# A change to a kernel

A Trainium2 kernel in Tile for eight cores. Each change is traced through the code before it is run; then its result is given, and at the end why.

## The reference

~~~python
import numpy as np
import jax
import jax.numpy as jnp
def _softmax(x, axis=-1):
    return jax.nn.softmax(x, axis=axis)
def _gelu(x):
    return jax.nn.gelu(x, approximate=True)
def _silu(x):
    return jax.nn.silu(x)
def _sigmoid(x):
    return jax.nn.sigmoid(x)
def _layernorm(x, axis=-1, eps=1e-05):
    m = jnp.mean(x, axis=axis, keepdims=True)
    v = jnp.var(x, axis=axis, keepdims=True)
    return (x - m) / jnp.sqrt(v + eps)
def _scatter_add(tgt, idx, src, axis=0):
    return tgt.at[idx].add(src)
def _segment_sum(src, seg, n):
    return jax.ops.segment_sum(src, seg, n)
kernel_name = 'mk_rec_standalone_d1_rec_r8_cd14e1'
def setup_float32(seed: int=0):
    np.random.seed(seed)
    _w = jnp.asarray
    def _rec_inputs():
        import jax
        import jax.numpy as jnp
        _rk = jax.random.key(0)
        r_F = -7.10856e-05 + 0.999911 * jax.random.normal(jax.random.fold_in(_rk, 1), (2048, 64, 128), jnp.float32)
        return r_F
    r_F = _rec_inputs()
    def _L0_rec_setup():
        import jax, jax.numpy as jnp
        import numpy as np
        B, NF, D = (1024, 64, 128)
        key = jax.random.key(0)
        k1, k2, k3, k4 = jax.random.split(key, 4)
        F = jax.random.normal(k1, (B, NF, D), dtype=jnp.float32)
        W = jax.random.normal(k2, (NF, NF, D), dtype=jnp.float32) * 0.05
        K_w = jax.random.normal(k3, (D, D), dtype=jnp.float32) * (1.0 / np.sqrt(D))
        Q_w = jax.random.normal(k4, (D, D), dtype=jnp.float32) * (1.0 / np.sqrt(D))
        return {'F': F, 'W': W, 'K_w': K_w, 'Q_w': Q_w}
    _L0_rec_all = _L0_rec_setup()
    _L0_rec_in = {k: v for k, v in _L0_rec_all.items() if k in ('W', 'K_w', 'Q_w')}
    del _L0_rec_all
    return {'r_F': r_F, 'L0_rec_W': _L0_rec_in['W'], 'L0_rec_K_w': _L0_rec_in['K_w'], 'L0_rec_Q_w': _L0_rec_in['Q_w']}
def reference_float32(r_F, L0_rec_W, L0_rec_K_w, L0_rec_Q_w):
    import jax
    import jax.numpy as jnp
    def _L0_rec_ref(F, W, K_w, Q_w):
        import jax, jax.numpy as jnp
        import numpy as np
        B, NF, D = (1024, 64, 128)
        Kf = jnp.einsum('bjd,ed->bje', F, K_w)
        S = jnp.einsum('bid,bjd->bij', F, Kf)
        out = jnp.einsum('bij,ijd->bid', S, W)
        out = out + jnp.einsum('bid,ed->bie', F, Q_w)
        return out
    y = _L0_rec_ref(r_F, L0_rec_W, L0_rec_K_w, L0_rec_Q_w)
    return y
_drawn_inputs = setup_float32
def setup_float32(seed=0):
    import zlib
    import numpy as np
    out = dict(_drawn_inputs(seed))
    spreads = {}
    factors = {}
    for name, (base, spread) in spreads.items():
        noise = np.random.default_rng([zlib.crc32(name.encode()), seed]).standard_normal(out[name].shape)
        drawn = base * np.exp(spread * noise) if base else spread * noise
        out[name] = jnp.asarray(drawn.astype(out[name].dtype))
    for name, factor in factors.items():
        out[name] = (out[name] * factor).astype(out[name].dtype)
    return out
def setup_inputs():
    return {k: jnp.asarray(v).astype(jnp.bfloat16) for k, v in setup_float32(0).items()}
def reference(**inputs):
    out = reference_float32(**{k: v.astype(jnp.float32) for k, v in inputs.items()})
    return jax.tree.map(lambda v: v.astype(jnp.bfloat16), out)
~~~

## The kernel

This version passes the check below.

~~~python
import contextlib
import numpy as np
from concourse import mybir
import concourse.bass as bass
from concourse.kernels.custom_comms.operand import get_peer_info
from concourse.libnrt import PhysicalAddress
from concourse.replica_groups import logical_to_physical_core_id
from concourse.masks import make_identity
BF = mybir.dt.bfloat16
F32 = mybir.dt.float32
ET = mybir.EngineType
NF, D = 64, 128
ROUNDS = [16, 16, 16] + [32] * 7
NE = 6
NR = len(ROUNDS)
STARTS = np.cumsum([0] + ROUNDS)[:-1].tolist()
EARLY = sum(ROUNDS[:NE])
LATE = sum(ROUNDS[NE:])
RU = 6
FBUFS = 3
UNITS = [(r, slice(t, t + 8)) for r, nb in enumerate(ROUNDS) for t in range(0, nb // 2, 8)]
def pieces(r, ts):
    return [slice(0, 4), slice(4, 8)] if r < 3 else [ts]
def input_shard_spec():
    return {}
def diag(ap, step, n):
    l = [list(x) for x in ap.ap]
    return bass.AP(ap.tensor, ap.offset, l[:2] + [[step, n]] + l[2:])
def rank_pa(arm, rank):
    logical = arm.logical - arm.logical % 8 + rank
    phys = logical_to_physical_core_id(logical, arm.node_id_4)
    return PhysicalAddress.from_phys(phys, node_id=arm.node_id_4)
def batch0(rank, r):
    if r < NE:
        return 8 * STARTS[r] + rank * ROUNDS[r]
    return 8 * EARLY + 7 * (STARTS[r] - EARLY) + (rank - 1) * ROUNDS[r]
def rows(x, b0, nb):
    return x[b0:b0 + nb].rearrange("b (h t) d -> (b h) t d", t=nb // 2)
def kernel(tc, ins, outs):
    nc = tc.nc
    F, W, Kw, Qw = ins["r_F"], ins["L0_rec_W"], ins["L0_rec_K_w"], ins["L0_rec_Q_w"]
    out = outs[0]
    with contextlib.ExitStack() as es:
        E = es.enter_context
        const = E(tc.sbuf_pool(name="const", bufs=1))
        opool = E(tc.sbuf_pool(name="opool", bufs=1))
        work = E(tc.sbuf_pool(name="work", bufs=1))
        loads = E(tc.sbuf_pool(name="loads", bufs=1))
        rpool = E(tc.sbuf_pool(name="rpool", bufs=1))
        psum = E(tc.psum_pool(name="psum", bufs=1))
        osb = [opool.tile([128, nb // 2, D], BF, name=f"o{r}") for r, nb in enumerate(ROUNDS)]
        recv = [rpool.tile([128, 7, 8, D], BF, name=f"recv{k}") for k in range(RU)]
        wt = [const.tile([128, 16, D], BF, name=f"wt{k}") for k in range(2)]
        wsh = [const.tile([128, 2, D], BF, name=f"wsh{k}") for k in range(2)]
        ksb = const.tile([128, D], BF, name="ksb")
        qsb = const.tile([128, D], BF, name="qsb")
        qT = const.tile([128, D], BF, name="qT")
        ident = const.tile([128, 128], BF, name="ident")
        warm = const.tile([128, 512], BF, name="warm")
        scr = const.tile([128, 8], BF, name="scr")
        fts = {}
        def f_tile(r):
            T = ROUNDS[r] // 2
            bufs = 3 if T == 8 else FBUFS
            fts[r] = loads.tile([128, T, D], BF, name=f"f{T}", tag=f"f{T}", bufs=bufs)
        n_first = sum(1 for nb in ROUNDS[:NE] if nb == 16)
        for r in range(NE):
            f_tile(r)
        pid = nc.scalar.partition_id()
        lsem = {r: tc.alloc_semaphore(f"ld{r}") for r in range(NE, NR)}
        def load_f(r):
            f_tile(r)
            n = ROUNDS[r]
            with tc.tile_critical(name=f"load{r}", done={(lsem[r], 16): [fts[r]]}):
                nc.scalar.dma_start(
                    out=fts[r][:], in_=rows(F[bass.ds(pid * n + batch0(0, r), n)], 0, n),
                    cond=(pid != 0), cond_hint=True).then_inc(lsem[r], 16)
        E(tc.manual_schedule())
        NU = len(UNITS)
        NC = NU - RU
        NP = sum(len(pieces(*u)) for u in UNITS)
        cc = E(tc.collective(replica_groups=[list(range(8))], shared_outs=[x[:] for x in recv] + [x[:] for x in wt],
                             sems=NP + NC + 3, alternate_barrier_sems=True))
        it = iter(cc.sems)
        rs = [[next(it) for _ in pieces(*u)] for u in UNITS]
        cs = [next(it) for _ in range(NC)]
        wsem = [next(it) for _ in range(2)]
        done = next(it)
        make_identity(nc, ident[:])
        nc.vector.memset(warm[:], 0.0)
        nc.gpsimd.dma_start(out=ksb[:], in_=Kw[:, :])
        nc.scalar.copy(scr[:], warm[:, 0:8])
        st = {nb: [const.tile([128, 32, 128], BF, name=f"st{nb}_{k}") for k in range(2)] for nb in (16, 32)}
        nc.vector.memset(st[16][0][:], 0.0)
        nc.gpsimd.memset(st[16][1][:], 0.0)
        for arm in tc.SwitchCoreId([ET.SP], n=128):
            me = arm.logical % 8
            nc.sync.dma_start(out=fts[0][:], in_=rows(F, batch0(me, 0), 16))
            for k in range(2):
                for h in range(2):
                    i0 = h * 32 + (me // 2) * 8 + k * 4 + (me % 2) * 2
                    last_shard = nc.sync.dma_start(out=wsh[k][h * 64:h * 64 + 64],
                                                   in_=W[i0:i0 + 2].rearrange("i j d -> j i d"))
            nc.sync.dma_start(out=qsb[:], in_=Qw[:, :])
            nc.sync.dma_start(out=fts[1][:], in_=rows(F, batch0(me, 1), ROUNDS[1]))
            for r in (2, 3):
                ld = nc.sync.dma_start(out=fts[r][:], in_=rows(F, batch0(me, r), ROUNDS[r]))
                tc.add_manual_dep(ld.ins, last_shard.ins.name, mybir.DependencyInfo(
                    mybir.DependencyClass.Sync, mybir.DependencyReason.DATA))
        for k in range(2):
            inc = cc.remote_dma_broadcast_einops(wt[k][:].rearrange("p (r u) d -> p r (u d)", r=8),
                                                 wsh[k][:].rearrange("p u d -> p (u d)"),
                                                 remote_sem=wsem[k], repeat="R p f -> S p R f")
            cc.wait_inc(wsem[k], inc, acquire=[wt[k][:]])
        nc.gpsimd.memset(st[32][0][:], 0.0)
        def evac(e, o, i):
            return nc.vector.tensor_copy(o, i) if e == 0 else nc.scalar.copy(o, i)
        pw = psum.tile([128, 512], F32, name="pw", tag="o1")
        def filler(n):
            for _ in range(n):
                nc.tensor.matmul(pw[:, 0:128], warm[:, 0:128], warm[:, 0:128], start=True, stop=True)
        ctx, left = {}, {}
        def begin(r):
            nb = ROUNDS[r]
            c = dict(nb=nb, T=nb // 2, nih=128 // nb, A=64 // nb, g={})
            c["ft"] = work.tile([128, nb, 64], BF, name="ft", tag="ft", bufs=3)
            c["ftc"] = c["ft"][:].rearrange("d b i -> d (b i)")
            c["ftf"] = c["ft"][:].rearrange("d b (h t) -> d (b h) t", t=c["T"])
            c["S"] = st[nb][sum(1 for x in ROUNDS[:r] if x == nb) % 2]
            ctx[r] = c
        def TR(r, k):
            c = ctx[r]
            if r == 0:
                for h in range(2):
                    p = psum.tile([128, 4, 128], BF, name="pft", tag=f"{('ft', 's')[h]}{k}")
                    for t in range(2):
                        nc.tensor.transpose(p[:, t, :], fts[r][:, k * 4 + h * 2 + t, :], ident[:])
                    t0 = k * 4 + h * 2
                    evac(h, c["ftf"][:, :, t0:t0 + 2].rearrange("d p t -> d t p"), p[:, 0:2])
                return
            p = psum.tile([128, 4, 128], BF, name="pft", tag=f"ft{k % 2}")
            for t in range(4):
                nc.tensor.transpose(p[:, t, :], fts[r][:, k * 4 + t, :], ident[:])
            evac(k % 2, c["ftf"][:, :, k * 4:k * 4 + 4].rearrange("d p t -> d t p"), p[:])
        def G(r, ch):
            c = ctx[r]
            pg = psum.tile([128, 512], F32, name="pg", tag=f"g{ch % 2}")
            nc.tensor.matmul(pg[:], ksb[:], c["ftc"][:, ch * 512:(ch + 1) * 512], start=True, stop=True)
            c["g"][ch] = work.tile([128, 512], BF, name="g", tag=f"g{ch % 2}", bufs=2)
            n = 256 if r == 0 else 512
            for h in range(512 // n):
                evac((ch + h) % 2 if r else h, c["g"][ch][:, h * n:(h + 1) * n], pg[:, h * n:(h + 1) * n])
        def SS(r, ch):
            c = ctx[r]
            A, T, nih, e, g = c["A"], c["T"], c["nih"], ch % 2, c["g"][ch]
            ps = psum.tile([128, 4, 128], F32, name="ps", tag=f"s{e}")
            for q in range(4):
                b = ch * 512 + q * 128
                nc.tensor.matmul(ps[:, q, :], c["ftc"][:, b:b + 128], g[:, q * 128:q * 128 + 128],
                                 start=(q == 0), stop=(q == 3))
            n = T // (2 if r == 0 else 1)
            for t0 in range(0, T, n):
                for bp in range(2):
                    for ihp in range(2):
                        hs = slice(ihp * 64, ihp * 64 + 64)
                        c0 = bp * 64 + ihp * 32
                        src = ps[bp * 64:bp * 64 + 64, :, c0:c0 + 32].rearrange(
                            "p q (a t) -> p q a t", a=A)[:, :, :, t0:t0 + n]
                        b0 = ch * 8 + bp
                        base = c["S"][hs, t0 * A:(t0 + n) * A:A].rearrange("p t (b h) -> p h b t", h=nih)[
                            :, ihp * A, b0:ch * 8 + 8:2]
                        evac(e, diag(base, 128 + 1, A), src)
        def O(r, k):
            c = ctx[r]
            A, T, S = c["A"], c["T"], c["S"]
            po = psum.tile([128, 4, 128], F32, name="po", tag=f"o{k % 2}")
            for t in range(4):
                for a in range(A):
                    x = a * T + k * 4 + t
                    nc.tensor.matmul(po[:, t, :], S[:, (k * 4 + t) * A + a, :], wt[(x >> 2) & 1][:, (x >> 3) * 4 + (x & 3), :], start=(t == 0 and a == 0), stop=False)
            for t in range(4):
                nc.tensor.matmul(po[:, t, :], c["ftf"][:, :, k * 4 + t], qT[:], start=False, stop=(t == 3))
            n = 2 if (r, k) == (0, 0) else 4
            for h in range(4 // n):
                left[r] = evac((k + h) % 2, osb[r][:, k * 4 + h * n:k * 4 + h * n + n, :], po[:, h * n:h * n + n])
        def C(r):
            return ROUNDS[r] // 8
        def run(items):
            for x in items:
                x[0](*x[1:])
        def load(r):
            if NE <= r < NR:
                load_f(r)
        def load_next():
            for arm in tc.SwitchCoreId([ET.SP], n=128):
                me = arm.logical % 8
                for r in range(4, NE):
                    ld = nc.sync.dma_start(out=fts[r][:], in_=rows(F, batch0(me, r), ROUNDS[r]))
                    if me:
                        tc.add_manual_dep(ld.ins, left[r - 4].ins.name, mybir.DependencyInfo(
                            mybir.DependencyClass.Sync, mybir.DependencyReason.DATA))
        def q_transpose():
            pq = psum.tile([128, 128], BF, name="pq", tag="g0")
            nc.tensor.transpose(pq[:], qsb[:], ident[:])
            nc.vector.tensor_copy(qT[:], pq[:])
        def zero(t):
            nc.vector.tensor_copy(t.rearrange("p (a b) d -> p a (b d)", b=4),
                                  warm[:].unsqueeze(1).to_broadcast([128, 4, 512]))
        run([(filler, 18), (begin, 0), (TR, 0, 0), (TR, 0, 1), (filler, 6),
             (G, 0, 0), (G, 0, 1), (filler, 4), (SS, 0, 0), (SS, 0, 1),
             (q_transpose,), (filler, 8), (O, 0, 0), (begin, 1), (TR, 1, 0), (TR, 1, 1), (O, 0, 1), (G, 1, 0), (G, 1, 1),
             (begin, 2), (TR, 2, 0), (TR, 2, 1), (SS, 1, 0), (SS, 1, 1), (zero, st[32][1][:, :16]), (G, 2, 0), (G, 2, 1),
             (O, 1, 0), (SS, 2, 0), (SS, 2, 1), (begin, 3), (TR, 3, 0), (TR, 3, 1), (zero, st[32][1][:, 16:]),
             (O, 1, 1), (load_next,), (TR, 3, 2), (TR, 3, 3), (O, 2, 0), (G, 3, 0), (G, 3, 1),
             (O, 2, 1), (SS, 3, 0), (SS, 3, 1), (G, 3, 2), (G, 3, 3), (begin, 4), (TR, 4, 0), (TR, 4, 1),
             (SS, 3, 2), (SS, 3, 3), (TR, 4, 2), (TR, 4, 3)])
        for r in range(3, NR):
            n1, n2 = r + 1 < NR, r + 2 < NR
            if n2:
                begin(r + 2)
            def opt(on, *items):
                if on:
                    run(items)
            O(r, 0)
            opt(n1, (G, r + 1, 0), (G, r + 1, 1))
            O(r, 1)
            opt(n1, (SS, r + 1, 0), (SS, r + 1, 1), (G, r + 1, 2), (G, r + 1, 3))
            opt(n2, (TR, r + 2, 0), (TR, r + 2, 1))
            O(r, 2)
            opt(n1, (SS, r + 1, 2), (SS, r + 1, 3))
            opt(n2, (TR, r + 2, 2), (TR, r + 2, 3))
            O(r, 3)
            load(r + 3)
        SP = nc.sync
        def store(r, q0, q1, buf, ts):
            nb, T, n = ROUNDS[r], ROUNDS[r] // 2, q1 - q0
            b0 = batch0(q0, r)
            dst = out[b0:b0 + n * nb].rearrange("(q b) (h t) d -> q (b h) t d", q=n, t=T)
            dst = dst.rearrange("q p t d -> p q t d")[:, :, ts]
            SP.dma_start(out=dst.rearrange("p q t d -> p q (t d)"), in_=buf.rearrange("p q t d -> p q (t d)"))
        for arm in tc.SwitchCoreId([ET.Pool, ET.SP], n=128):
            me = arm.logical % 8
            if me == 0:
                infos = [(rank_pa(arm, q), get_peer_info(arm.pa, rank_pa(arm, q)).peer_dma_mask) for q in range(1, 8)]
                tot = sum(bin(get_peer_info(pa, arm.pa).peer_dma_mask).count("1") for pa, _ in infos)
                cc.wait_entry_barrier(synchronizes=[x[:] for x in recv])
                def arrive(u):
                    r, ts = UNITS[u]
                    for sem, p in zip(rs[u], pieces(r, ts)):
                        cc.wait_inc(sem, tot, acquire=[recv[u % RU][:, :, p.start - ts.start:p.stop - ts.start]])
                for u in range(RU):
                    arrive(u)
                for u, (r, ts) in enumerate(UNITS):
                    buf = recv[u % RU]
                    if r < NE:
                        for p in pieces(r, ts):
                            store(r, 0, 1, osb[r][:, p].unsqueeze(1), p)
                    for p in pieces(r, ts):
                        step = max(1, 8 // (p.stop - p.start))
                        for q in range(1, 8, step):
                            q1 = min(q + step, 8)
                            store(r, q, q1, buf[:, q - 1:q1 - 1, p.start - ts.start:p.stop - ts.start], p)
                    if u < NC:
                        for pa, m in infos:
                            cc.remote_sem_update(cs[u], pid=pa.pnc, routing_id=pa.rid,
                                                 dma_engine_mask=m & -m, release=[buf[:]], local_sem=done)
                        arrive(u + RU)
                cc.wait_inc(done, 7 * NC, block_collective=True)
            else:
                dst = rank_pa(arm, 0)
                m = get_peer_info(arm.pa, dst).peer_dma_mask
                for u, (r, ts) in enumerate(UNITS):
                    if u >= RU:
                        cc.wait_inc(cs[u - RU], 1, block_collective=True)
                    for sem, p in zip(rs[u], pieces(r, ts)):
                        cc.remote_dma(recv[u % RU][:, me - 1, p.start - ts.start:p.stop - ts.start], osb[r][:, p],
                                      remote_sem=sem, pid=dst.pnc, routing_id=dst.rid, dma_engine_mask=m)
~~~

## The check

Each version is built for the chip and then run in the instruction-level simulator with its race detector on. The run must end, and the outputs must be finite and agree with the reference within bounds. A version can fail by a data race, a semaphore race, a deadlock, NaN or inf, wrong values, a read of memory that it has not written, or a refusal by the build. The simulator fills memory that was never written with NaN and refuses most reads of bytes that still belong to an earlier tile. Tile gives a tile its slot at its first write; tiles of one tag take their slots in the order in which the code first writes them, while other ready work may be reordered; a deadlock over slots is found when the kernel is built.

## Change 1, to the kernel above

~~~diff
--- before.py
+++ after.py
@@ -10,15 +10,19 @@
 F32 = mybir.dt.float32
 ET = mybir.EngineType
 NF, D = 64, 128
-ROUNDS = [16, 16, 16] + [32] * 7
-NE = 6
+ROUNDS = [16, 16, 16] + [32] * 7 + [16]
+NE = 4
 NR = len(ROUNDS)
-STARTS = np.cumsum([0] + ROUNDS)[:-1].tolist()
 EARLY = sum(ROUNDS[:NE])
-LATE = sum(ROUNDS[NE:])
 RU = 6
-FBUFS = 3
+FBUFS = 2
 UNITS = [(r, slice(t, t + 8)) for r, nb in enumerate(ROUNDS) for t in range(0, nb // 2, 8)]
+def ranks(r):
+    return range(8) if r < NE else range(4, 8) if r == NR - 1 else range(1, 8)
+def groups(r):
+    if r == 0:
+        return [[(1, 2), (6, 8)], [(2, 6)]]
+    return [[(max(1, ranks(r)[0]), 8)]]
 def pieces(r, ts):
     return [slice(0, 4), slice(4, 8)] if r < 3 else [ts]
 def input_shard_spec():
@@ -32,8 +36,10 @@
     return PhysicalAddress.from_phys(phys, node_id=arm.node_id_4)
 def batch0(rank, r):
     if r < NE:
-        return 8 * STARTS[r] + rank * ROUNDS[r]
-    return 8 * EARLY + 7 * (STARTS[r] - EARLY) + (rank - 1) * ROUNDS[r]
+        return 8 * sum(ROUNDS[:r]) + rank * ROUNDS[r]
+    if r == NR - 1:
+        return 8 * EARLY + (rank - 4) * ROUNDS[r]
+    return 8 * EARLY + 4 * ROUNDS[-1] + 7 * sum(ROUNDS[NE:r]) + (rank - 1) * ROUNDS[r]
 def rows(x, b0, nb):
     return x[b0:b0 + nb].rearrange("b (h t) d -> (b h) t d", t=nb // 2)
 def kernel(tc, ins, outs):
@@ -64,10 +70,10 @@
             bufs = 3 if T == 8 else FBUFS
             fts[r] = loads.tile([128, T, D], BF, name=f"f{T}", tag=f"f{T}", bufs=bufs)
         n_first = sum(1 for nb in ROUNDS[:NE] if nb == 16)
-        for r in range(NE):
+        for r in range(NE + 1):
             f_tile(r)
         pid = nc.scalar.partition_id()
-        lsem = {r: tc.alloc_semaphore(f"ld{r}") for r in range(NE, NR)}
+        lsem = {r: tc.alloc_semaphore(f"ld{r}") for r in range(NE + 1, NR)}
         def load_f(r):
             f_tile(r)
             n = ROUNDS[r]
@@ -78,11 +84,11 @@
         E(tc.manual_schedule())
         NU = len(UNITS)
         NC = NU - RU
-        NP = sum(len(pieces(*u)) for u in UNITS)
+        NP = sum(len(pieces(*u)) * len(groups(u[0])) for u in UNITS)
         cc = E(tc.collective(replica_groups=[list(range(8))], shared_outs=[x[:] for x in recv] + [x[:] for x in wt],
                              sems=NP + NC + 3, alternate_barrier_sems=True))
         it = iter(cc.sems)
-        rs = [[next(it) for _ in pieces(*u)] for u in UNITS]
+        rs = [[[next(it) for _ in groups(u[0])] for _ in pieces(*u)] for u in UNITS]
         cs = [next(it) for _ in range(NC)]
         wsem = [next(it) for _ in range(2)]
         done = next(it)
@@ -93,6 +99,9 @@
         st = {nb: [const.tile([128, 32, 128], BF, name=f"st{nb}_{k}") for k in range(2)] for nb in (16, 32)}
         nc.vector.memset(st[16][0][:], 0.0)
         nc.gpsimd.memset(st[16][1][:], 0.0)
+        def after(x, y):
+            tc.add_manual_dep(x.ins, y.ins.name, mybir.DependencyInfo(
+                mybir.DependencyClass.Sync, mybir.DependencyReason.DATA))
         for arm in tc.SwitchCoreId([ET.SP], n=128):
             me = arm.logical % 8
             nc.sync.dma_start(out=fts[0][:], in_=rows(F, batch0(me, 0), 16))
@@ -103,10 +112,7 @@
                                                    in_=W[i0:i0 + 2].rearrange("i j d -> j i d"))
             nc.sync.dma_start(out=qsb[:], in_=Qw[:, :])
             nc.sync.dma_start(out=fts[1][:], in_=rows(F, batch0(me, 1), ROUNDS[1]))
-            for r in (2, 3):
-                ld = nc.sync.dma_start(out=fts[r][:], in_=rows(F, batch0(me, r), ROUNDS[r]))
-                tc.add_manual_dep(ld.ins, last_shard.ins.name, mybir.DependencyInfo(
-                    mybir.DependencyClass.Sync, mybir.DependencyReason.DATA))
+            after(nc.sync.dma_start(out=fts[2][:], in_=rows(F, batch0(me, 2), ROUNDS[2])), last_shard)
         for k in range(2):
             inc = cc.remote_dma_broadcast_einops(wt[k][:].rearrange("p (r u) d -> p r (u d)", r=8),
                                                  wsh[k][:].rearrange("p u d -> p (u d)"),
@@ -189,16 +195,15 @@
             for x in items:
                 x[0](*x[1:])
         def load(r):
-            if NE <= r < NR:
+            if NE < r < NR:
                 load_f(r)
-        def load_next():
+        def load_next(r):
             for arm in tc.SwitchCoreId([ET.SP], n=128):
                 me = arm.logical % 8
-                for r in range(4, NE):
+                if me in ranks(r):
                     ld = nc.sync.dma_start(out=fts[r][:], in_=rows(F, batch0(me, r), ROUNDS[r]))
                     if me:
-                        tc.add_manual_dep(ld.ins, left[r - 4].ins.name, mybir.DependencyInfo(
-                            mybir.DependencyClass.Sync, mybir.DependencyReason.DATA))
+                        after(ld, left[r - 3])
         def q_transpose():
             pq = psum.tile([128, 128], BF, name="pq", tag="g0")
             nc.tensor.transpose(pq[:], qsb[:], ident[:])
@@ -208,28 +213,28 @@
                                   warm[:].unsqueeze(1).to_broadcast([128, 4, 512]))
         run([(filler, 18), (begin, 0), (TR, 0, 0), (TR, 0, 1), (filler, 6),
              (G, 0, 0), (G, 0, 1), (filler, 4), (SS, 0, 0), (SS, 0, 1),
-             (q_transpose,), (filler, 8), (O, 0, 0), (begin, 1), (TR, 1, 0), (TR, 1, 1), (O, 0, 1), (G, 1, 0), (G, 1, 1),
-             (begin, 2), (TR, 2, 0), (TR, 2, 1), (SS, 1, 0), (SS, 1, 1), (zero, st[32][1][:, :16]), (G, 2, 0), (G, 2, 1),
+             (q_transpose,), (filler, 8), (O, 0, 0), (begin, 1), (TR, 1, 0), (TR, 1, 1), (O, 0, 1), (load_next, 3),
+             (G, 1, 0), (G, 1, 1), (begin, 2), (TR, 2, 0), (TR, 2, 1), (SS, 1, 0), (SS, 1, 1),
+             (zero, st[32][1][:, :16]), (G, 2, 0), (G, 2, 1),
              (O, 1, 0), (SS, 2, 0), (SS, 2, 1), (begin, 3), (TR, 3, 0), (TR, 3, 1), (zero, st[32][1][:, 16:]),
-             (O, 1, 1), (load_next,), (TR, 3, 2), (TR, 3, 3), (O, 2, 0), (G, 3, 0), (G, 3, 1),
-             (O, 2, 1), (SS, 3, 0), (SS, 3, 1), (G, 3, 2), (G, 3, 3), (begin, 4), (TR, 4, 0), (TR, 4, 1),
+             (O, 1, 1), (zero, fts[4][:]), (load_next, 4), (TR, 3, 2), (TR, 3, 3), (O, 2, 0), (G, 3, 0), (G, 3, 1),
+             (load, 5), (O, 2, 1), (SS, 3, 0), (SS, 3, 1), (G, 3, 2), (G, 3, 3), (begin, 4), (TR, 4, 0), (TR, 4, 1),
              (SS, 3, 2), (SS, 3, 3), (TR, 4, 2), (TR, 4, 3)])
+        def has(f, r, k):
+            if r < NR and k < C(r):
+                f(r, k)
         for r in range(3, NR):
-            n1, n2 = r + 1 < NR, r + 2 < NR
-            if n2:
+            if r + 2 < NR:
                 begin(r + 2)
-            def opt(on, *items):
-                if on:
-                    run(items)
             O(r, 0)
-            opt(n1, (G, r + 1, 0), (G, r + 1, 1))
+            has(G, r + 1, 0), has(G, r + 1, 1)
             O(r, 1)
-            opt(n1, (SS, r + 1, 0), (SS, r + 1, 1), (G, r + 1, 2), (G, r + 1, 3))
-            opt(n2, (TR, r + 2, 0), (TR, r + 2, 1))
-            O(r, 2)
-            opt(n1, (SS, r + 1, 2), (SS, r + 1, 3))
-            opt(n2, (TR, r + 2, 2), (TR, r + 2, 3))
-            O(r, 3)
+            has(SS, r + 1, 0), has(SS, r + 1, 1), has(G, r + 1, 2), has(G, r + 1, 3)
+            has(TR, r + 2, 0), has(TR, r + 2, 1)
+            has(O, r, 2)
+            has(SS, r + 1, 2), has(SS, r + 1, 3)
+            has(TR, r + 2, 2), has(TR, r + 2, 3)
+            has(O, r, 3)
             load(r + 3)
         SP = nc.sync
         def store(r, q0, q1, buf, ts):
@@ -241,13 +246,16 @@
         for arm in tc.SwitchCoreId([ET.Pool, ET.SP], n=128):
             me = arm.logical % 8
             if me == 0:
-                infos = [(rank_pa(arm, q), get_peer_info(arm.pa, rank_pa(arm, q)).peer_dma_mask) for q in range(1, 8)]
-                tot = sum(bin(get_peer_info(pa, arm.pa).peer_dma_mask).count("1") for pa, _ in infos)
+                peers = {q: (rank_pa(arm, q), get_peer_info(arm.pa, rank_pa(arm, q)).peer_dma_mask) for q in range(1, 8)}
+                inc = {q: bin(get_peer_info(pa, arm.pa).peer_dma_mask).count("1") for q, (pa, _) in peers.items()}
                 cc.wait_entry_barrier(synchronizes=[x[:] for x in recv])
                 def arrive(u):
                     r, ts = UNITS[u]
-                    for sem, p in zip(rs[u], pieces(r, ts)):
-                        cc.wait_inc(sem, tot, acquire=[recv[u % RU][:, :, p.start - ts.start:p.stop - ts.start]])
+                    for k, p in enumerate(pieces(r, ts)):
+                        for g, sem in zip(groups(r), rs[u][k]):
+                            cc.wait_inc(sem, sum(inc[q] for q0, q1 in g for q in range(q0, q1)), acquire=[
+                                recv[u % RU][:, q0 - 1:q1 - 1, p.start - ts.start:p.stop - ts.start] for q0, q1 in g])
+                acks = 0
                 for u in range(RU):
                     arrive(u)
                 for u, (r, ts) in enumerate(UNITS):
@@ -257,21 +265,30 @@
                             store(r, 0, 1, osb[r][:, p].unsqueeze(1), p)
                     for p in pieces(r, ts):
                         step = max(1, 8 // (p.stop - p.start))
-                        for q in range(1, 8, step):
-                            q1 = min(q + step, 8)
-                            store(r, q, q1, buf[:, q - 1:q1 - 1, p.start - ts.start:p.stop - ts.start], p)
+                        for g in groups(r):
+                            for q0, q1 in g:
+                                for q in range(q0, q1, step):
+                                    e = min(q + step, q1)
+                                    store(r, q, e, buf[:, q - 1:e - 1, p.start - ts.start:p.stop - ts.start], p)
                     if u < NC:
-                        for pa, m in infos:
-                            cc.remote_sem_update(cs[u], pid=pa.pnc, routing_id=pa.rid,
-                                                 dma_engine_mask=m & -m, release=[buf[:]], local_sem=done)
+                        for q in ranks(UNITS[u + RU][0]):
+                            if q:
+                                pa, m = peers[q]
+                                cc.remote_sem_update(cs[u], pid=pa.pnc, routing_id=pa.rid,
+                                                     dma_engine_mask=m & -m, release=[buf[:]], local_sem=done)
+                                acks += 1
                         arrive(u + RU)
-                cc.wait_inc(done, 7 * NC, block_collective=True)
+                cc.wait_inc(done, acks, block_collective=True)
             else:
                 dst = rank_pa(arm, 0)
                 m = get_peer_info(arm.pa, dst).peer_dma_mask
                 for u, (r, ts) in enumerate(UNITS):
+                    if me not in ranks(r):
+                        continue
                     if u >= RU:
                         cc.wait_inc(cs[u - RU], 1, block_collective=True)
-                    for sem, p in zip(rs[u], pieces(r, ts)):
+                    which = [any(q0 <= me < q1 for q0, q1 in g) for g in groups(r)].index(True)
+                    for sems, p in zip(rs[u], pieces(r, ts)):
+                        sem = sems[which]
                         cc.remote_dma(recv[u % RU][:, me - 1, p.start - ts.start:p.stop - ts.start], osb[r][:, p],
                                       remote_sem=sem, pid=dst.pnc, routing_id=dst.rid, dma_engine_mask=m)
~~~

### Trace

1. Hunks in the diff's order.
 - Constants: `ROUNDS` gains a last `[16]`, so NR=11. `NE` goes 6→4 and `FBUFS` 3→2. `ranks` and `groups` are new.
 - `batch0`: new numbering of batches, with a case for the last round.
 - `f_tile` now runs for rounds 0..4; `lsem` covers 5..10.
 - Semaphore counts: `NP` and `rs` are now per group.
 - `after` helper; the first SP arm no longer loads round 3.
 - `load` and `load_next(r)`: round 3 is loaded after O(0,1), round 4 after O(1,1).
 - Schedule: `(zero, fts[4][:])`, `(load, 5)`, and `has` in place of `opt`.
 - Core 0's arm: per-group waits and stores, acks by `ranks`, an `acks` count.
 - Sender arm: ranks skipped, semaphore chosen by group.

2. Does `batch0` tile the 2048 batches? EARLY = 16·3+32 = 80, so rounds 0..3 on eight ranks cover 0..639. The last round gives 640+(rank-4)·16, so ranks 4..7 cover 640..703. Rounds 4..9 start at 640+64 = 704 and take 7·32 = 224 each: 704+6·224 = 2048. The cover is exact and disjoint, so the output is written once everywhere.

3. `load_f` uses `pid * n + batch0(0, r)`. For r=10 this is 576+16·pid: ranks 4..7 get 640, 656, 672, 688, matching `batch0`. Ranks 1..3 read 592..639, real finite data whose result is never sent. For r=4+j, j≥1, the base is 704+224j-32+32·pid, which equals the per-rank start. In bounds everywhere; pid 0 is masked by `cond=(pid != 0)`.

4. Slots of tag f16, now two. First writes in order: fts[3] (`load_next(3)`), fts[4] (the zero), fts[5] (`load(5)`), then 6..9. Round 5 takes the slot of 3, whose last reader is TR(3,3), emitted before `(load, 5)`. At the end of iteration r, `load(r + 3)` takes the slot of r+1. TR(4,*) is emitted before the loop, and for r≥4 TR(r+1,*) stands in iteration r-1; r=6 loads 9 over 7, read in iteration 5. Round 10 is T=8, the fourth tile of three f8 slots, over fts[0], read in round 0. Every release stands before the claim in program order, so ACT waiting at a load cannot hold back the TR it needs: the evacuations before that TR precede the load on ACT. No cycle.

5. What does core 0 read as fts[4]? `me in ranks(4)` is false for me=0, so no DMA. `(zero, fts[4][:])` runs on every core before `load_next(4)` and TR(4,0). The shape is [128,16,128] → [128,4,512], and `warm` broadcasts to [128,4,512]; a VectorE copy within SBUF is legal. On core 0 fts[5] lies over round 3's loaded bytes, fts[6] over the zeros, fts[10] over round 0's data. All are finite, and core 0 stores only `r < NE`. The critical section's `done` list names the tile for the masked load, a form unchanged here.

6. On cores 1..7 the zero and the DMA write the same tile. Both are accesses of fts[4] in program order, so Tile orders the DMA after the copy and TR(4) after the DMA. Core 0's arm in `load_next(4)` holds no DMA, so the arms differ in how many SP DMAs complete before a common reader. How `SwitchCoreId` evens that out is not printed. The closing switch also has SP DMAs only on core 0, but no compute reads follow that one. This remains an unknown, not a finding.

7. `after(ld, left[r - 3])`: r=3 needs left[0], set by O(0,0) and again by O(0,1), and `(load_next, 3)` follows (O,0,1). r=4 needs left[1], set by O(1,1), before `(load_next, 4)`. Both keys exist and point backwards. TR(3,0) comes after `load_next(3)`, so there is no read before the write.

8. Loop ends. r=3: begin(5), O(3,0), G(4,0..1), O(3,1), SS(4,0..1), G(4,2..3), TR(5,0..1), and so on. r=8: begin(10); TR(10,0) and TR(10,1) pass `k < C(r)` with C(10)=2, and TR(10,2) does not. r=9: G(10,0..1) and SS(10,0..1). r=10: O(10,0), O(10,1); O(10,2) is dropped. Indices stay within T=8. Tag ft has three bufs for rounds r, r+1, r+2, and TR(r+2) is emitted after all reads of r-1.

9. Is the reused S clean for round 10? Three earlier 16s give index 3%2=1, so st[16][1], used by round 1 with the same nb, A and nih. SS writes the same diagonal blocks and leaves the rest zero. O(1,*) read it long before; the write after read is tracked.

10. Space: osb grows 8·256 = 2048 bytes, f16 drops one 4096-byte slot; a net fall. Semaphores: 18 units, NC=12, NP = 4+2+2+15 = 23, so the collective takes 38 against 34, and lsem 6 against 4. The Trainium skill's quick reference gives 256 semaphores per core; six more is small growth.

11. Group semaphores. Round 0: group 0 has ranks 1, 6, 7 and group 1 has 2..5, together all seven. Core 0 waits for the sum of `inc[q]` over a group; senders pick the `which` group holding `me`, and `rs[u][k]` and `zip(rs[u], pieces)` use the same piece index. me=1 → 0, me=3 → 1, me=7 → 0. Later rounds have one group, (1,8) or (4,8). Each semaphore meets exactly the increments it waits for, so no partial sum can pass. Stores take (1,2), (6,8), then (2,4), (4,6), inside the acquired regions; for u=17, step=1 and q=4..7 at recv[5][:,3:7].

12. Acks. u=0 acks for unit 6 (round 4) to ranks 1..7; u=5 for unit 11 likewise; u=11 for unit 17 to ranks 4..7. `acks` = 11·7+4 = 81, each adding one to `done`. Sender u=17 waits on cs[11] only if in `ranks(10)`; ranks 1..3 continue past it. Waits and signals pair exactly. `release=[buf[:]]` covers all stores of recv[5] for unit 11 before its reuse, so the remote write cannot overtake a store's read.

13. Names: `STARTS` and `LATE` have no remaining uses; `inc` is rebound to a dict only after the broadcast loop; `after` is defined before its first use. No PSUM tag or bank assignment changes.

14. Weighing: no fault found. The riskiest new access is core 0's read of fts[4], closed by `(zero, fts[4][:])` before `(load_next, 4)`. The residue is the uneven arm of step 6. The forecast is a pass.

Verdict before the run: it passes the check (chance of passing: 82 in 100).

### Result

The version passed the check.

## Why change 1 passed

A near version failed with a semaphore race:

~~~text
concourse.bass_interp.WorkerRaceCondition: Worker process crashed during simulation: 1 (exit code 1)
Worker 1 raised bass_rust.SemaphoreRace: SP (I-16986) waits for semaphore $107 collective_0_88 >= 16, which can be met by core 6 (I-2789) (incremented it to 8), core 7 (I-2822) (incremented it to 16) and also by core 1 (I-3163) (incremented it to 32): on hardware the wait may pass after either.
~~~

From that version to this one:

~~~diff
--- before.py
+++ after.py
@@ -254,6 +254,6 @@
                     for k, p in enumerate(pieces(r, ts)):
                         for g, sem in zip(groups(r), rs[u][k]):
-                            for q0, q1 in g:
-                                cc.wait_inc(sem, sum(inc[q] for q in range(q0, q1)), acquire=[recv[u % RU][:, q0 - 1:q1 - 1, p.start - ts.start:p.stop - ts.start]])
+                            cc.wait_inc(sem, sum(inc[q] for q0, q1 in g for q in range(q0, q1)), acquire=[
+                                recv[u % RU][:, q0 - 1:q1 - 1, p.start - ts.start:p.stop - ts.start] for q0, q1 in g])
                 acks = 0
                 for u in range(RU):
~~~

The fragile place is round 0. There `groups(0)` puts ranks 1, 6 and 7 on one semaphore while `recv` is acquired as two ranges, `(1, 2)` and `(6, 8)`. The passing `arrive` announces one count, `sum(inc[q] for q0, q1 in g for q in range(q0, q1))`, with both ranges in `acquire`. In this kernel a `wait_inc` without `block_collective=True` executes nothing and holds no engine; the SP stores reading those ranges wait. The message has cores 6 and 7 reach 16 and core 1 reach 32, so the counts are 8, 8 and 16. The full 32 needs all three senders in any order.

The near version announced each range separately on that same semaphore. The first, for `(1, 2)`, gives a threshold of 16. Cores 6 and 7 make 16 together, and core 1 makes 16 alone: exactly the two ways the message lists for `$107`. Likely the waiting SP instruction is the store of rank 1's slab, which could then read `recv` before core 1's data arrived.

Group `(2, 6)` and every later round have one range per semaphore, so they already waited for the whole sum.

The rule, drawn from the message: the count of a wait must not be reachable by different sets of increments, unless each increment that the wait does not count is ordered after the wait or after the increments that it counts. The Trainium skill's DMA page agrees that an intermediate value does not say which bytes have landed.

On a chip. No chip run of this version is shown, and a pass in the simulator leaves that open.

The trace in hindsight. The forecast was right. Step 11 decided it: group 0 holds ranks 1, 6, 7, core 0 waits for the whole group's sum, and "no partial sum can pass", which is the condition the near version broke. Step 12's 11·7+4 = 81 acks and step 10's 23+12+3 = 38 semaphores recount correctly. Step 6 rested on left-out lines of `SwitchCoreId` and stayed open; the pass settles for the simulator that the arm without a DMA on core 0 does no harm. Step 5's masked load, with its `done` list, was accepted by its form; the pass supports it in the simulator only.

To carry over. When a change splits arrivals into sender groups with one semaphore each, check that every wait on a semaphore asks for the total of all senders that increment it, save increments ordered after the wait or after those that it counts, even where the buffer ranges acquired are several.
